# Cross-attention followed by a quantised ternary-weight gated squared-ReLU feed-forward layer

A Trainium2 kernel in raw Bass, and a series of changes to it. Each change is traced through the code, then its result is given.

The kernel runs an attention phase over 16 batches and then a feed-forward phase over 28 tiles of 128 tokens, with an instruction stream per engine and explicit semaphores. In the feed-forward phase the tensor engine fills gate and up products for four chunks of 512 columns into the two `gu` buffers. ScalarE applies Relu and Square, VectorE multiplies into `h` and finds its maximum, and ScalarE quantises `h` into `hq`. The tensor engine then transposes `hq` and computes the down product one tile later, and `residual` adds it to `xr`. Data hand-offs between engines use semaphores such as `hq_done` and `y_done`, while `vchain` with the Python-side count `done[0]` orders VectorE's own dependent instructions.

## The inputs

The reference program's inputs, by name, type and shape:

~~~text
x: float32 [16, 224, 512]
ctx_768: float32 [16, 750, 384]
L0_xattn_Wq: float32 [512, 512]
L0_xattn_Wk: float32 [512, 384]
L0_xattn_Wv: float32 [512, 384]
L0_xattn_Wo: float32 [512, 512]
L0_xattn_bo: float32 [512]
L0_ffn_w_gate: float32 [2048, 512]
L0_ffn_w_up: float32 [2048, 512]
L0_ffn_w_down: float32 [512, 2048]
~~~

## The kernel

This version passes the check below. Parts that the changes do not touch are left out, as marked.

~~~python
import concourse.bass as bass
from concourse import mybir
from contextlib import ExitStack
fp32 = mybir.dt.float32
fp32r = mybir.dt.float32r
fp16 = mybir.dt.float16
bf16 = mybir.dt.bfloat16
int32 = mybir.dt.int32
int8 = mybir.dt.int8
ALU = mybir.AluOpType
ACT = mybir.ActivationFunctionType
AX = mybir.AxisListType
B, LQ, D = 16, 224, 512
LK, DC = 750, 384
H, HD = 4, 128
FF = 2048
TOK = B * LQ
QT, QR = 2, LQ // 2
KT, KR = 6, LK // 6
KD, KC = D // 128, DC // 128
BANK = 512
CA = 376
ATT_SCALE = float(HD) ** -0.5
LN_EPS = 1e-5
Q_EPS = 1e-5
QMAX = 127.0
ROUND = 1536.0
GUESS = 1597463007.0
NEWTON = 3
PIECE = 1024
PIECES = D * FF // 128 // PIECE
AT_ONCE = 4
HALF = 3 * PIECES // AT_ONCE
PIECE_AFTER = [5, 25, 28, 29]
assert 2 * HALF < B - 1 and AT_ONCE == len(PIECE_AFTER)
ORDER = [("S", 0, 0), ("S", 0, 1), ("V", 0), ("S", 1, 0), ("S", 1, 1), ("V", 1), ("V", 2),
# ... lines 37 to 40 left out
NEXT = ("K", "XT", "Q")
FIRST = [u for u in ORDER if u[0] in NEXT]
LAST = [u for u in ORDER if u[0] not in NEXT]
SPLIT = ("V", "T", "PV", "K", "XT", "Q")
UNITS = len(ORDER)
SPLITS = sum(u[0] in SPLIT for u in ORDER)
SLOTS = 4
VCHAIN = 6
PCHAIN = 4 * NEWTON - 1
assert UNITS % SLOTS == 0
class Units:
    def __init__(self, order, b=None):
        self.order = order
        ahead = order is FIRST
        self.shift = -len(FIRST) % SLOTS if ahead else 0
        self.filled_before = 0 if ahead else b * UNITS + len(FIRST)
        self.split_before = 0 if ahead else b * SPLITS + len(FIRST)
        self.splits = [u for u in order if u[0] in SPLIT]
    def __iter__(self):
        return iter(enumerate(self.order))
    def slot(self, j):
        return (j + self.shift) % SLOTS
    def filled(self, j):
        return self.filled_before + j + 1
    def split(self, unit):
        return self.split_before + self.splits.index(unit) + 1
def head_tile(b, h, q):
    return b * H * QT + h * QT + q + 1
def attention(nc, x, kvT, wqT, wkT, wvT, woT, wffn, ident_d, x1_d, ternary, wmean):
    with ExitStack() as ctx:
        def sb(name, shape, dt=fp32):
            return ctx.enter_context(nc.sbuf_tensor("a_" + name, shape, dt))
        def sem(name):
            return ctx.enter_context(nc.semaphore("a_" + name))
# ... lines 75 to 114 left out
        psum = [ctx.enter_context(nc.psum_tensor(f"a_unit{i}", [128, 2 * BANK], fp32)) for i in range(SLOTS)]
# ... lines 116 to 145 left out
        WIDE = slice(BANK - CA, BANK - CA + LK)
        TR = slice(BANK - 3 * QR, BANK + 3 * QR)
        def over_batches(engine, batch, between=None):
            with engine.Fori(0, HALF) as b:
                batch(b, False, "sum")
            if between:
                between()
            with engine.Fori(HALF, 2 * HALF) as b:
                batch(b, False, "ternary")
            with engine.Fori(2 * HALF, B - 1) as b:
                batch(b, False, None)
            batch(B - 1, True, None)
        @block.sync
        def _(sp):
            sp.sem_inc(x1_stored, 16)
            names = list(weights)
            def load_weight(i):
                src, t = weights[names[i]]
                if i >= 2:
                    sp.wait_ge(w_lo_done, i - 1)
                sp.dma_start(w_stage[i % 2][:, 0:t, :], src.rearrange("(t p) n -> p t n", p=128))\
                  .then_inc(w_in[i % 2], 16)
            def load_stage(b):
                sp.dma_start(kv_stage[:], kvT[bass.ds(b, 1), :, :].rearrange("a (t p) n -> p (a t) n", p=128))\
                  .then_inc(stage_in, 16)
            def load_x(dst, b, signal):
                sp.dma_start(dst[:], x[bass.ds(b * LQ, LQ), :].rearrange("(t p) n -> p t n", p=QR))\
                  .then_inc(signal, 16)
            load_weight(0)
            load_stage(0)
            load_x(xln, 0, xln_in)
            load_weight(1)
            sp.dma_start(ident[:], ident_d).then_inc(const_in, 16)
            load_weight(2)
            load_weight(3)
            sp.wait_ge(w_lo_done, 4)
            def load_piece(b, k, pieces):
                if pieces:
                    sp.wait_ge(piece_used, AT_ONCE * b + k + 1)
                    n = AT_ONCE * (b - (0 if pieces == "sum" else HALF)) + k
                    sp.dma_start(piece[:, k % 2, :], wffn[bass.ds(n, 1), :, :].rearrange("a p n -> p (a n)"))\
                      .then_inc(piece_in[k % 2], 16)
            def batch(b, last, pieces):
                if not last:
                    sp.wait_ge(units_filled, Units(ORDER, b).filled(-1) - QT)
                    load_x(xln, b + 1, xln_in)
                load_piece(b, 0, pieces)
                if not last:
                    sp.wait_ge(kv_lo_done, b + 1)
                    load_stage(b + 1)
                load_piece(b, 1, pieces)
                sp.wait_ge(x1_stored, 16 * b + 16)
                load_x(xres, b, xres_in)
                load_piece(b, 2, pieces)
                load_piece(b, 3, pieces)
                sp.wait_ge(x1_done, QT * b + 2 * QT)
                sp.dma_start(x1_d[bass.ds(b * LQ, LQ), :].rearrange("(t p) n -> p t n", p=QR), xres[:])\
                  .then_inc(x1_stored, 16)
            over_batches(sp, batch)
            sp.wait_ge(x1_stored, 16 * B + 16)
        @block.gpsimd
        def _(pool):
            def load_hi(b):
                pool.dma_start(kv_hi[:], kvT[bass.ds(b, 1), :, :].rearrange("a (t p) n -> p (a t) n", p=128))\
                    .then_inc(kv_hi_in, 16)
            def newton(b):
                pool.wait_ge(guess_done, b + 1)
                for i in range(NEWTON):
                    steps = [lambda: nc.gpsimd.tensor_tensor(newt[:], rstd[:], rstd[:], ALU.mult),
                             lambda: nc.gpsimd.tensor_tensor(newt[:], newt[:], minus_half_var[:], ALU.mult),
                             lambda: nc.gpsimd.tensor_tensor(newt[:], newt[:], one_half[:], ALU.add),
                             lambda: nc.gpsimd.tensor_tensor(rstd[:], rstd[:], newt[:], ALU.mult)]
                    for k, step in enumerate(steps):
                        if 4 * i + k < PCHAIN:
                            step().then_inc(pchain, 1)
                            pool.wait_ge(pchain, PCHAIN * b + 4 * i + k + 1)
                        else:
                            step().then_inc(rstd_done, 1)
            def normalise(b, h, q):
                pool.wait_ge(rinv_done, head_tile(b, h, q))
                i = h * QT + q
                nc.gpsimd.tensor_tensor(probs[:, h % 2, q, :], probs[:, h % 2, q, :],
                                        rinv[:, i:i + 1].to_broadcast([QR, LK]), ALU.mult).then_inc(probs_done, 1)
            load_hi(0)
            nc.gpsimd.memset(one_half[:], 1.5).then_inc(one_half_set, 1)
            pool.wait_ge(one_half_set, 1)
            newton(0)
            def batch(b, last, pieces):
                for h in range(H):
                    for q in range(QT):
                        normalise(b, h, q)
                    if h == 1 and not last:
                        newton(b + 1)
                    if h == 0 and not last:
                        pool.wait_ge(units_filled, Units(ORDER, b).filled(ORDER.index(("V", 2))))
                        load_hi(b + 1)
            def add_sums():
                pool.wait_ge(piece_used, AT_ONCE * HALF + 2)
                nc.gpsimd.partition_all_reduce(allsums[:], sums[:], 128, bass.bass_isa.ReduceOp.add)\
                    .then_inc(allsums_done, 1)
            over_batches(pool, batch, between=add_sums)
# ... lines 247 to 264 left out
        @block.scalar
        def _(act):
            def split_weight(i):
                n = list(weights)[i]
                act.wait_ge(w_in[i % 2], 16 * (i // 2) + 16)
                nc.scalar.activation(w_hi[n][:], w_stage[i % 2][:, 0:weights[n][1], :], ACT.Copy)\
                    .then_inc(w_hi_done, 1)
            def batch(units, b):
                for j, u in units:
                    if b is None and u == ("XT", 0):
                        split_weight(1)
                    if u[0] == "S":
                        _, h, q = u
                        i = h * QT + q
                        act.wait_ge(max_done, head_tile(b, h, q))
                        nc.scalar.activation(probs[:, h % 2, q, :], psum[units.slot(j)][0:QR, WIDE], ACT.Exp,
                                             bias=negmax[:, i:i + 1], accum_out=rowsum[:, i:i + 1])\
                            .then_inc(exp_done, 1)
                    if u[0] in SPLIT:
                        src, hi, _, factor = copied(units.slot(j), *u)
                        act.wait_ge(units_filled, units.filled(j))
                        nc.scalar.activation(hi, src, ACT.Copy, scale=factor).then_inc(hi_done, 1)
            split_weight(0)
            batch(Units(FIRST), None)
            split_weight(2)
            split_weight(3)
            over_batches(act, lambda b, last, _: batch(Units(LAST if last else ORDER, b), b))
        @block.vector
        def _(dve):
            def split_weight(i):
                n = list(weights)[i]
                dve.wait_ge(w_hi_done, i + 1)
                nc.vector.tensor_tensor(w_lo[n][:], w_stage[i % 2][:, 0:weights[n][1], :],
                                        w_hi[n][:].bitcast(fp32), ALU.subtract).then_inc(w_lo_done, 1)
            def layernorm_stats(b):
                done = [VCHAIN * b]
                def link(*instructions):
                    for ins in instructions:
                        ins.then_inc(vchain, 1)
                        done[0] = done[0] + 1
                    dve.wait_ge(vchain, done[0])
                dve.wait_ge(xln_in, 16 * b + 16)
                for q in range(QT):
                    nc.vector.bn_stats(stats[:, q, :], xln[:, q, :]).then_inc(vchain, 1)
                done[0] = done[0] + QT
                dve.wait_ge(vchain, done[0])
                nc.vector.memset(half[:], 0.0)
                link(*[nc.vector.bn_aggr(meanvar[:, q, :], stats[:, q, :]) for q in range(QT)])
                link(nc.vector.tensor_scalar(vare[:], meanvar[:, :, 1], LN_EPS, None, ALU.add))
                link(nc.vector.tensor_scalar(half[:].bitcast(int32), vare[:].bitcast(int32), 1, None,
                                             ALU.arith_shift_right))
                nc.vector.tensor_scalar(minus_half_var[:], vare[:], -0.5, None, ALU.mult)
                nc.vector.tensor_scalar(rstd[:].bitcast(int32), half[:].bitcast(int32), -1.0, GUESS,
                                        ALU.mult, ALU.add).then_inc(guess_done, 1)
            def split_kv(b):
                dve.wait_ge(kv_hi_in, 16 * b + 16)
                dve.wait_ge(stage_in, 16 * b + 16)
                nc.vector.tensor_tensor(kv_lo[:], kv_stage[:], kv_hi[:].bitcast(fp32), ALU.subtract)\
                    .then_inc(kv_lo_done, 1)
            def use_piece(b, k, pieces):
# ... lines 325 to 330 left out
                else:
# ... lines 332 to 334 left out
                    ins = nc.vector.scalar_tensor_tensor(t, w, above_at[:, bass.ds(n, 1)], t,
                                                         ALU.is_gt, ALU.subtract)
                ins.then_inc(piece_used, 1)
            def weight_means():
                dve.wait_ge(allsums_done, 1)
# ... lines 340 to 345 left out
                for m in range(3):
                    at = slice(m * PIECES, (m + 1) * PIECES)
                    mean = wmean[:, m:m + 1].to_broadcast([128, PIECES])
                    nc.vector.tensor_scalar(above_at[:, at], mean, 0.5, None, ALU.mult).then_inc(wchain, 1)
                    nc.vector.tensor_scalar(below_at[:, at], mean, -0.5, None, ALU.mult).then_inc(wchain, 1)
                dve.wait_ge(wchain, 8)
            def layernorm_apply(b):
                dve.wait_ge(rstd_done, b + 1)
                for q in range(QT):
                    nc.vector.tensor_scalar(xln[:, q, :], xln[:, q, :], meanvar[:, q, 0:1], rstd[:, q:q + 1],
                                            ALU.subtract, ALU.mult).then_inc(xn_done, 1)
            def invert_sum(b, h, q):
                i = h * QT + q
                dve.wait_ge(exp_done, head_tile(b, h, q))
                nc.vector.reciprocal(rinv[:, i:i + 1], rowsum[:, i:i + 1]).then_inc(rinv_done, 1)
            def batch(units, b, last=False, pieces=None):
                for j, u in units:
# ... lines 363 to 373 left out
                    elif u[0] == "O":
# ... lines 375 to 378 left out
                        nc.vector.tensor_tensor(xres[:, q, :], psum[slot][0:QR, 0:D], xres[:, q, :], ALU.add)\
                            .then_inc(x1_done, 1)
                    else:
                        src, hi, lo, factor = copied(slot, *u)
                        dve.wait_ge(hi_done, units.split(u))
                        if factor == 1.0:
                            ins = nc.vector.tensor_tensor(lo, src, hi.bitcast(fp32), ALU.subtract)
                        else:
                            ins = nc.vector.scalar_tensor_tensor(lo, src, factor, hi.bitcast(fp32),
                                                                 ALU.mult, ALU.subtract)
                        ins.then_inc(lo_done, 1)
                    if j >= 2 and units.order[j - 2][0] == "S":
                        invert_sum(b, *units.order[j - 2][1:])
                    if u == ("V", 0) and not last:
                        layernorm_stats(b + 1)
                    if u == ("S", H - 1, QT - 1) and not last:
                        split_kv(b + 1)
                    if pieces and j in PIECE_AFTER:
                        use_piece(b, PIECE_AFTER.index(j), pieces)
            dve.sem_inc(x1_done, QT)
            dve.sem_inc(piece_used, 2)
            layernorm_stats(0)
            split_weight(0)
            split_kv(0)
            batch(Units(FIRST), None)
            split_weight(2)
            split_weight(3)
            over_batches(dve, lambda b, last, pieces: batch(Units(LAST if last else ORDER, b), b, last, pieces),
                         between=weight_means)
        @block.tensor
        def _(pe):
            def product(out, left, right, start, stop):
                pairs = ((left[1], right[0]), (left[0], right[1]), (left[0], right[0]))
                for n, (a, c) in enumerate(pairs):
                    last = nc.tensor.matmul(out, a, c, start=start and n == 0, stop=stop and n == 2)
                return last
            def both(hi, lo, *at):
                return hi[at], lo[at]
            def fill(slot, kind, *a):
                u = psum[slot]
                every = slice(None)
                if kind == "K":
                    head = slice(a[0] * HD, (a[0] + 1) * HD)
                    for lo_col, n in ((0, CA), (CA, LK - CA)):
                        for k in range(KC):
                            last = product(u[:, BANK - CA + lo_col:BANK - CA + lo_col + n],
                                           both(w_hi["K"], w_lo["K"], every, k, head),
                                           both(kv_hi, kv_lo, every, k, slice(lo_col, lo_col + n)),
                                           k == 0, k == KC - 1)
                if kind == "V":
                    for t in range(2):
                        rows = slice((2 * a[0] + t) * KR, (2 * a[0] + t + 1) * KR)
                        for k in range(KC):
                            last = product(u[0:KR, t * BANK:(t + 1) * BANK],
                                           both(kv_hi, kv_lo, every, k, rows),
                                           both(w_hi["V"], w_lo["V"], every, k, every), k == 0, k == KC - 1)
# ... lines 435 to 438 left out
                if kind == "Q":
                    for h in range(H):
                        at = (h // 2) * BANK + (h % 2) * LQ
                        for k in range(KD):
                            last = product(u[:, at:at + LQ].rearrange("p (t n) -> p t n", t=QT),
                                           both(w_hi["Q"], w_lo["Q"], every, k, slice(h * HD, (h + 1) * HD)),
                                           both(xt_hi, xt_lo, every, every, k, every), k == 0, k == KD - 1)
                if kind == "S":
                    h, q = a
                    for lo_col, n in ((0, CA), (CA, LK - CA)):
                        last = product(u[0:QR, BANK - CA + lo_col:BANK - CA + lo_col + n],
                                       both(q_hi, q_lo, every, h, slice(q * QR, (q + 1) * QR)),
                                       both(k_hi, k_lo, every, h, slice(lo_col, lo_col + n)), True, True)
                if kind == "T":
                    h, q = a
                    for t in range(KT):
                        at = TR.start + t * QR
                        last = nc.tensor.transpose(u[0:KR, at:at + QR], probs[:, h % 2, q, t * KR:(t + 1) * KR],
                                                   ident[0:QR, 0:QR])
                if kind == "PV":
                    for t in range(KT):
                        last = product(u[:, 0:LQ].rearrange("p (t n) -> p t n", t=QT),
                                       both(v_hi, v_lo, every, t, slice(a[0] * HD, (a[0] + 1) * HD)),
                                       both(pt_hi, pt_lo, every, every, t, every), t == 0, t == KT - 1)
                if kind == "O":
                    for h in range(H):
                        last = product(u[0:QR, 0:D], both(c_hi, c_lo, every, h, slice(a[0] * QR, (a[0] + 1) * QR)),
                                       both(w_hi["O"], w_lo["O"], every, h, every), h == 0, h == H - 1)
                last.then_inc(units_filled, 1)
            def wait_operands(units, b, j, kind, *a):
                following = 0 if b is None else b + 1
                if kind == "K" and a[0] == 0:
                    pe.wait_ge(kv_lo_done, following + 1)
                if kind == "XT":
                    pe.wait_ge(xn_done, QT * following + a[0] + 1)
                if kind == "Q" and b is None:
                    pe.wait_ge(w_lo_done, 2)
                if kind == "O" and a[0] == 0:
                    pe.wait_ge(w_lo_done, 4)
                if kind == "Q":
                    pe.wait_ge(lo_done, units.split(("XT", QT - 1)))
                if kind == "S" and j == 0:
                    pe.wait_ge(lo_done, units.split_before)
                if kind == "T":
                    pe.wait_ge(probs_done, head_tile(b, *a))
                if kind == "PV":
                    pe.wait_ge(lo_done, units.split(("T", a[0], QT - 1)))
                if kind == "O" and a[0] == 0:
                    pe.wait_ge(lo_done, units.split(("PV", H - 1)))
            def wait_slot(units, b, j):
                if j >= SLOTS:
                    u = units.order[j - SLOTS]
                    if u[0] == "S":
                        pe.wait_ge(exp_done, head_tile(b, *u[1:]))
                    elif u[0] == "O":
                        pe.wait_ge(x1_done, QT * b + u[1] + 1 + QT)
                    else:
                        pe.wait_ge(lo_done, units.split(u))
                elif b is not None and j >= SLOTS - QT:
                    pe.wait_ge(x1_done, QT * b + j - (SLOTS - QT) + 1)
            def batch(units, b):
                for j, u in units:
                    wait_operands(units, b, j, *u)
                    wait_slot(units, b, j)
                    fill(units.slot(j), *u)
            pe.wait_ge(w_lo_done, 1)
            pe.wait_ge(const_in, 16)
            batch(Units(FIRST), None)
            pe.wait_ge(w_lo_done, 3)
            over_batches(pe, lambda b, last, _: batch(Units(LAST if last else ORDER, b), b))
TILES = TOK // 128
CHUNKS = FF // BANK
FT = FF // 128
STATS_LINKS = 4
LINKS = 20
def feed_forward(nc, x1_d, bo, ternary, wmean, ident16_d, out):
    with ExitStack() as ctx:
        def sb(name, shape, dt=fp32):
            return ctx.enter_context(nc.sbuf_tensor("f_" + name, shape, dt))
        def sem(name):
            return ctx.enter_context(nc.semaphore("f_" + name))
        def ps(name, shape, dt=fp32):
            return ctx.enter_context(nc.psum_tensor("f_" + name, shape, dt))
        w = [sb(n, [128, PIECES, PIECE], bf16) for n in ("gate", "up", "down_w")]
        gate, up, down_w = (z[:, :, :] for z in w)
        wg, wu = (z.rearrange("p (t c) n -> p t (c n)", t=KD) for z in (gate, up))
        wd = down_w.rearrange("p t (c n) -> p (t c) n", n=D)
        bias = sb("bias", [128, D])
        gate2up = sb("gate2up", [128, 1])
        down_q = sb("down_q", [128, 1])
        ident = sb("ident", [128, 128], fp16)
        xl = sb("xl", [128, D])
        xr = sb("xr", [128, D])
        stats = sb("stats", [128, 6])
        mv = sb("mv", [128, 2])
        vare, half, rstd, newt = (sb(n, [128, 1]) for n in ("vare", "half", "rstd", "newt"))
        minus_half_var = sb("minus_half_var", [128, 1])
        one_half = sb("one_half", [128, 1])
        xmax, xclip, xrec, xscale, xstep, xcube = (sb(n, [128, 1]) for n in
                                                  ("xmax", "xclip", "xrec", "xscale", "xstep", "xcube"))
        hfac = sb("hfac", [128, 1])
        hmax3 = sb("hmax3", [128, CHUNKS - 1])
        hbound = sb("hbound", [128, 2])
        hclip, hrec, hscale = (sb(n, [128, 1]) for n in ("hclip", "hrec", "hscale"))
        ystep = sb("ystep", [128, 1])
        xq = sb("xq", [128, D], fp16)
        xqT = sb("xqT", [128, KD, 128], bf16)
        r = sb("r", [128, CHUNKS, BANK])
        h = sb("h", [128, FF])
        hq = sb("hq", [128, FF], fp16)
        hqT = sb("hqT", [128, FT, 128], bf16)
        gu = [ps(f"gu{i}", [128, 2, BANK]) for i in range(2)]
        hT = [ps(f"hT{i}", [128, FT // 2, 128], fp16) for i in range(2)]
        down = ps("down", [128, D])
        xT = ps("xT", [128, KD, 128], fp16)
        const_in = sem("const_in")
# ... lines 555 to 563 left out
        pchain = sem("pchain")
        vchain = sem("vchain")
        xq_done = sem("xq_done")
        xT_filled = sem("xT_filled")
# ... lines 568 to 572 left out
        h_done = sem("h_done")
        hscale_done = sem("hscale_done")
        hq_done = sem("hq_done")
        hT_filled = sem("hT_filled")
        hqT_done = sem("hqT_done")
# ... lines 578 to 581 left out
        def over_tiles(engine, step):
            step(0, True, 2)
            with engine.Fori(1, TILES - 2) as i:
                step(i, False, 2)
            step(TILES - 2, False, 1)
            step(TILES - 1, False, 0)
        @block.sync
        def _(sp):
            def load_xl(i):
                sp.dma_start(xl[:], x1_d[bass.ds(i * 128, 128), :]).then_inc(xl_in, 16)
            def load_xr(i):
                sp.wait_ge(y_stored, 16 * i + 16)
                sp.dma_start(xr[:], x1_d[bass.ds(i * 128, 128), :]).then_inc(xr_in, 16)
            def store(i):
                sp.wait_ge(y_done, i + 2)
                sp.dma_start(out[bass.ds(i * 128, 128), :], xr[:]).then_inc(y_stored, 16)
            sp.sem_inc(y_stored, 16)
            load_xl(0)
            sp.dma_start(bias[:], bo.to_broadcast([128, D])).then_inc(const_in, 16)
            sp.dma_start(ident[:], ident16_d).then_inc(const_in, 16)
            sp.wait_ge(xq_done, 1)
            load_xl(1)
            def step(i, first, left):
                if not first:
                    load_xr(i - 1)
                if left == 2:
                    sp.wait_ge(xq_done, i + 2)
                    load_xl(i + 2)
                if not first:
                    store(i - 1)
            over_tiles(sp, step)
            load_xr(TILES - 1)
            store(TILES - 1)
            sp.wait_ge(y_stored, 16 * TILES + 16)
        @block.gpsimd
        def _(pool):
            nc.gpsimd.memset(one_half[:], 1.5).then_inc(one_half_set, 1)
            pool.wait_ge(one_half_set, 1)
            def newton(i):
                pool.wait_ge(guess_done, i + 1)
                for n in range(NEWTON):
                    steps = [lambda: nc.gpsimd.tensor_tensor(newt[:], rstd[:], rstd[:], ALU.mult),
                             lambda: nc.gpsimd.tensor_tensor(newt[:], newt[:], minus_half_var[:], ALU.mult),
                             lambda: nc.gpsimd.tensor_tensor(newt[:], newt[:], one_half[:], ALU.add),
                             lambda: nc.gpsimd.tensor_tensor(rstd[:], rstd[:], newt[:], ALU.mult)]
                    for k, s in enumerate(steps):
                        if 4 * n + k < PCHAIN:
                            s().then_inc(pchain, 1)
                            pool.wait_ge(pchain, PCHAIN * i + 4 * n + k + 1)
                        else:
                            s().then_inc(rstd_done, 1)
            def add_bias(x1, arrived, signal, i):
                pool.wait_ge(arrived, 16 * i + 16)
                nc.gpsimd.tensor_tensor(x1[:], x1[:], bias[:], ALU.add).then_inc(signal, 1)
            pool.wait_ge(const_in, 32)
            add_bias(xl, xl_in, xl_biased, 0)
            newton(0)
            add_bias(xl, xl_in, xl_biased, 1)
            def step(i, first, left):
                if left:
                    newton(i + 1)
                if not first:
                    add_bias(xr, xr_in, xr_biased, i - 1)
                if left == 2:
                    add_bias(xl, xl_in, xl_biased, i + 2)
            over_tiles(pool, step)
            add_bias(xr, xr_in, xr_biased, TILES - 1)
        @block.scalar
        def _(act):
            def copy_xT(i):
                act.wait_ge(xT_filled, i + 1)
                nc.scalar.activation(xqT[:], xT[:], ACT.Copy, bias=-ROUND).then_inc(xqT_done, 1)
            def copy_hT(i):
                for n in range(2):
                    act.wait_ge(hT_filled, 2 * i + n + 1)
                    nc.scalar.activation(hqT[:, n * FT // 2:(n + 1) * FT // 2, :], hT[n][:], ACT.Copy, bias=-ROUND)\
                        .then_inc(hqT_done, 1)
            def convert(m):
                nc.scalar.activation(w[m][:], ternary[:, m * PIECES:(m + 1) * PIECES, :], ACT.Copy)\
                    .then_inc(w_ready[m], 1)
            def quantise_h(i, n):
                if n == 0:
                    act.wait_ge(hscale_done, i + 1)
                half_h = slice(n * FF // 2, (n + 1) * FF // 2)
                nc.scalar.activation(hq[:, half_h], h[:, half_h], ACT.Copy, bias=ROUND, scale=hscale[:])\
                    .then_inc(hq_done, 1)
            convert(1)
            copy_xT(0)
            def step(i, first, left):
                for c in range(CHUNKS):
                    if c == CHUNKS - 1 and not first:
                        copy_hT(i - 1)
                    act.wait_ge(gate_filled, CHUNKS * i + c + 1)
                    if not first:
                        act.wait_ge(h_done, CHUNKS * (i - 1) + c + 1)
                    nc.scalar.activation(r[:, c, :], gu[c % 2][:, 0, :], ACT.Relu).then_inc(relu_done, 1)
                    if c < 2 and not first:
                        quantise_h(i - 1, c)
                    act.wait_ge(relu_done, CHUNKS * i + c + 1)
                    nc.scalar.activation(r[:, c, :], r[:, c, :], ACT.Square).then_inc(square_done, 1)
                if left:
                    copy_xT(i + 1)
            over_tiles(act, step)
            for n in range(2):
                quantise_h(TILES - 1, n)
            copy_hT(TILES - 1)
        @block.vector
        def _(dve):
            done = [0]
            def link(ins, sem_=wchain):
                ins.then_inc(sem_, 1)
                done[0] = done[0] + 1
                dve.wait_ge(sem_, done[0])
            def mark(ins):
                ins.then_inc(vchain, 1)
                done[0] = done[0] + 1
            def layernorm_stats(i):
                dve.wait_ge(xl_biased, i + 1)
                nc.vector.bn_stats(stats[:], xl[:]).then_inc(vchain, 1)
                done[0] = done[0] + 1
                dve.wait_ge(vchain, done[0])
                nc.vector.memset(half[:], 0.0)
                link(nc.vector.bn_aggr(mv[:], stats[:]), vchain)
                link(nc.vector.tensor_scalar(vare[:], mv[:, 1:2], LN_EPS, None, ALU.add), vchain)
                link(nc.vector.tensor_scalar(half[:].bitcast(int32), vare[:].bitcast(int32), 1, None,
                                             ALU.arith_shift_right), vchain)
                nc.vector.tensor_scalar(minus_half_var[:], vare[:], -0.5, None, ALU.mult)
                nc.vector.tensor_scalar(rstd[:].bitcast(int32), half[:].bitcast(int32), -1.0, GUESS,
                                        ALU.mult, ALU.add).then_inc(guess_done, 1)
            def quantise_x(i, odd):
                dve.wait_ge(rstd_done, i + 1)
                link(nc.vector.tensor_scalar(xl[:], xl[:], mv[:, 0:1], rstd[:], ALU.subtract, ALU.mult), vchain)
                link(nc.vector.tensor_reduce(xmax[:], xl[:], AX.X, ALU.max, apply_absolute_value=True), vchain)
                link(nc.vector.tensor_scalar(xclip[:], xmax[:], Q_EPS, None, ALU.max), vchain)
                mark(nc.vector.tensor_scalar(xstep[:], xclip[:], 1.0 / QMAX, None, ALU.mult))
                link(nc.vector.reciprocal(xrec[:], xclip[:]), vchain)
                mark(nc.vector.tensor_scalar(xcube[:], xstep[:], xstep[:], xstep[:], ALU.mult, ALU.mult))
                link(nc.vector.tensor_scalar(xscale[:], xrec[:], QMAX, None, ALU.mult), vchain)
                nc.vector.tensor_scalar(xq[:], xl[:], xscale[:], ROUND, ALU.mult, ALU.add).then_inc(xq_done, 1)
            link(nc.vector.tensor_scalar(gate2up[:], wmean[:, 0:1], wmean[:, 0:1], wmean[:, 1:2], ALU.mult, ALU.mult))
            link(nc.vector.tensor_scalar(down_q[:], wmean[:, 2:3], 1.0 / QMAX, None, ALU.mult))
            done[0] = 0
            nc.vector.tensor_copy(w[0][:], ternary[:, 0:PIECES, :]).then_inc(w_ready[0], 1)
            layernorm_stats(0)
            quantise_x(0, 0)
            nc.vector.tensor_copy(w[2][:], ternary[:, 2 * PIECES:, :]).then_inc(w_ready[2], 1)
            layernorm_stats(1)
            ahead = done[0]
            dve.sem_inc(y_done, 1)
            def output_step(i):
                dve.wait_ge(y_done, i + 1)
                mark(nc.vector.tensor_scalar(ystep[:], hclip[:], down_q[:], None, ALU.mult))
            def residual(i):
                dve.wait_ge(down_filled, i + 1)
                dve.wait_ge(xr_biased, i + 1)
                nc.vector.scalar_tensor_tensor(xr[:], down[:], ystep[:], xr[:], ALU.mult, ALU.add)\
                    .then_inc(y_done, 1)
            def step(i, first, left):
                done[0] = ahead + (0 if first else (i - 1) * LINKS + FIRST_LINKS[0])
                if left == 0:
                    done[0] -= STATS_LINKS
                start = done[0]
                for c in range(CHUNKS):
                    if c == 1:
                        if not first:
                            output_step(i - 1)
                        mark(nc.vector.tensor_scalar(hfac[:], xcube[:], gate2up[:], None, ALU.mult))
                    if c == 2 and left:
                        quantise_x(i + 1, None)
                    dve.wait_ge(square_done, CHUNKS * i + c + 1)
                    dve.wait_ge(up_filled, CHUNKS * i + c + 1)
                    nc.vector.tensor_tensor(h[:, c * BANK:(c + 1) * BANK], gu[c % 2][:, 1, :], r[:, c, :],
                                            ALU.mult).then_inc(h_done, 1)
                    if c == 3:
                        dve.wait_ge(vchain, done[0])
                        mark(nc.vector.tensor_scalar(hbound[:, 1:2], hmax3[:, 1:2], hfac[:], hbound[:, 0:1],
                                                     ALU.mult, ALU.max))
                    if c >= 1:
                        dve.wait_ge(h_done, CHUNKS * i + c + 1)
                        part = h[:, (c if c > 1 else 0) * BANK:(c + 1) * BANK]
                        ins = nc.vector.tensor_reduce(hmax3[:, c - 1:c], part, AX.X, ALU.max,
                                                      apply_absolute_value=True)
                    if c == 1:
                        link(ins, vchain)
                        mark(nc.vector.tensor_scalar(hbound[:, 0:1], hmax3[:, 0:1], hfac[:], Q_EPS, ALU.mult, ALU.max))
                    elif c == 2:
                        mark(ins)
                    elif c == 3:
                        link(ins, vchain)
                link(nc.vector.tensor_scalar(hclip[:], hmax3[:, 2:3], hfac[:], hbound[:, 1:2], ALU.mult, ALU.max), vchain)
                link(nc.vector.reciprocal(hrec[:], hclip[:]), vchain)
                nc.vector.tensor_scalar(hscale[:], hrec[:], hfac[:], QMAX, ALU.mult, ALU.mult)\
                    .then_inc(hscale_done, 1)
                if not first:
                    residual(i - 1)
                if left == 2:
                    layernorm_stats(i + 2)
                return done[0] - start
            FIRST_LINKS = [0]
            FIRST_LINKS[0] = step(0, True, 2)
            assert FIRST_LINKS[0] + 1 == LINKS, FIRST_LINKS
            with dve.Fori(1, TILES - 2) as i:
                step(i, False, 2)
            step(TILES - 2, False, 1)
            step(TILES - 1, False, 0)
            output_step(TILES - 1)
            dve.wait_ge(vchain, done[0])
            residual(TILES - 1)
        @block.tensor
        def _(pe):
            def transpose_x(i):
                pe.wait_ge(xq_done, i + 1)
                for k in range(KD):
                    last = nc.tensor.transpose(xT[:, k, :], xq[:, k * 128:(k + 1) * 128], ident[:])
                last.then_inc(xT_filled, 1)
            def transpose_h(i):
                for n in range(2):
                    pe.wait_ge(hq_done, 2 * i + n + 1)
                    for t in range(FT // 2):
                        at = (n * FT // 2 + t) * 128
                        last = nc.tensor.transpose(hT[n][:, t, :], hq[:, at:at + 128], ident[:])
                    last.then_inc(hT_filled, 1)
            def down_half(i, n):
                pe.wait_ge(hqT_done, 2 * i + n + 1)
                if n == 0:
                    pe.wait_ge(y_done, i + 1)
                for t in range(n * FT // 2, (n + 1) * FT // 2):
                    last = nc.tensor.matmul(down[:], hqT[:, t, :], wd[:, t, :], start=t == 0, stop=t == FT - 1)
                if n == 1:
                    last.then_inc(down_filled, 1)
            pe.wait_ge(const_in, 32)
            transpose_x(0)
            for m in range(3):
                pe.wait_ge(w_ready[m], 1)
            def step(i, first, left):
                pe.wait_ge(xqT_done, i + 1)
                for c in range(CHUNKS):
                    if c == CHUNKS - 1 and not first:
                        transpose_h(i - 1)
                    for n, (side, used, filled) in enumerate(((wg, relu_done, gate_filled),
                                                              (wu, h_done, up_filled))):
                        if not first or c >= 2:
                            pe.wait_ge(used, CHUNKS * i + c - 1)
                        for k in range(KD):
                            ins = nc.tensor.matmul(gu[c % 2][:, n, :], xqT[:, k, :],
                                                   side[:, k, c * BANK:(c + 1) * BANK],
                                                   start=k == 0, stop=k == KD - 1)
                        ins.then_inc(filled, 1)
                if not first:
                    down_half(i - 1, 0)
                if left:
                    transpose_x(i + 1)
                if not first:
                    down_half(i - 1, 1)
            over_tiles(pe, step)
            transpose_h(TILES - 1)
            down_half(TILES - 1, 0)
            down_half(TILES - 1, 1)
def kernel(x, ctx_768, L0_xattn_Wq, L0_xattn_Wk, L0_xattn_Wv, L0_xattn_Wo, L0_xattn_bo,
           L0_ffn_w_gate, L0_ffn_w_up, L0_ffn_w_down):
# ... lines 842 to 844 left out
    def pieces(a):
        a = np.asarray(a).T
        a = a.reshape(a.shape[0] // 128, 128, a.shape[1]).transpose(1, 0, 2)
        return a.reshape(128, PIECES, PIECE).transpose(1, 0, 2)
    def turned(a):
        return np.ascontiguousarray(np.asarray(a).T)
# ... lines 851 to 860 left out
    t = {n: nc.dram_tensor(n, a.shape, mybir.dt.from_np(a.dtype), kind="ExternalInput").ap()
         for n, a in arrays.items()}
    x1 = nc.dram_tensor("x1", (TOK, D), fp32, kind="Internal").ap()
    out = nc.dram_tensor("out_y", (TOK, D), fp32, kind="ExternalOutput").ap()
    with ExitStack() as ctx:
        ternary = ctx.enter_context(nc.sbuf_tensor("ternary", [128, 3 * PIECES, PIECE], int8))
        wmean = ctx.enter_context(nc.sbuf_tensor("wmean", [128, 3], fp32))
# ... lines 868 to 873 left out
~~~

## The check

Each version is built for the chip and then run in the instruction-level simulator with its race detector on. The run must end, and the outputs must be finite and agree with the reference within bounds. A version can fail by a data race (a PSUM bank conflict among them), a semaphore race, a deadlock, NaN or inf, wrong values, a read of memory that it has not written, or a refusal by the build. The simulator fills memory that was never written with NaN and refuses most reads of bytes that still belong to an earlier tile.

## Change 1, to the kernel above

~~~diff
--- before.py
+++ after.py
@@ -772,10 +772,10 @@
                 link(nc.vector.reciprocal(hrec[:], hclip[:]), vchain)
                 nc.vector.tensor_scalar(hscale[:], hrec[:], hfac[:], QMAX, ALU.mult, ALU.mult)\
                     .then_inc(hscale_done, 1)
+                if left == 2:
+                    layernorm_stats(i + 2)
                 if not first:
                     residual(i - 1)
-                if left == 2:
-                    layernorm_stats(i + 2)
                 return done[0] - start
             FIRST_LINKS = [0]
             FIRST_LINKS[0] = step(0, True, 2)
@@ -785,7 +785,6 @@
             step(TILES - 2, False, 1)
             step(TILES - 1, False, 0)
             output_step(TILES - 1)
-            dve.wait_ge(vchain, done[0])
             residual(TILES - 1)
         @block.tensor
         def _(pe):
~~~

The change calls `layernorm_stats(i + 2)` before `residual(i - 1)` in each vector step, and drops the wait on `vchain` ahead of the last `residual`. Two things are to be checked: whether `xl_biased` can reach the count that `layernorm_stats(i + 2)` awaits without `residual(i - 1)` having run, and whether the write of `ystep` by `output_step(TILES - 1)` is complete before `residual(TILES - 1)` reads it.

`layernorm_stats(i + 2)` awaits `xl_biased` of i + 3, raised by the Pool's bias add for tile i + 2 in its step i. Ahead of that add stand `newton(i + 1)`, fed by statistics issued a step earlier, and the `xr` bias add for tile i - 1. That load waits for `y_stored` of 16 * i, hence for `y_done` of i, which `residual(i - 2)` raised in step i - 1. `load_xl(i + 2)` waits for `xq_done` of i + 2, raised at chunk 2 of step i. No chain contains `residual(i - 1)`, so the new order cannot block.

Inside a step, `link` calls after `output_step(i - 1)` await counts that include its `mark`. After the last step, `output_step(TILES - 1)` marks its write of `ystep` and nothing awaits that increment. `residual(TILES - 1)` waits only on `down_filled` and `xr_biased`, which depend on VectorE work no later than `residual(TILES - 2)`, issued before the write. The Trainium skill ("VectorE: DVE Perf Modes") says program order does not make a same-engine read-after-write safe, so the read of `ystep` races its write.

Verdict: it fails with a data race.

Result: the version failed with a data race.

~~~text
RaceCondition: Single-core race (core 0)
READ(f_ystep) without proper synchronization with prior op WRITE(f_ystep) which is DVE instruction #1759, but this READ is only synchronized with DVE instructions through #1758.
Prior Instruction I-4655 : DVE TensorScalarPtr wait:S[f_y_done]>=28 out=[dt.float32@f_ystep_set:[[1, 128], [1, 1]]] in=[dt.float32@f_hclip_set:[[1, 128], [1, 1]], dt.float32@f_down_q_set:[[1, 128], [1, 1]]] op0=AluOpType.mult reverse0=False op1=AluOpType.bypass reverse1=False apply_transpose=False is_tensor_scalar_addr=False is_scalar_tensor_tensor=False is_tensor_tensor_scan=False negate_second_output=False  update:S[f_vchain]++1
[cut]
~~~

## Change 2, to the kernel above

This one passes the check and is taken as given; a later change starts from it.

~~~diff
--- before.py
+++ after.py
@@ -510,7 +510,7 @@
 CHUNKS = FF // BANK
 FT = FF // 128
 STATS_LINKS = 4
-LINKS = 20
+LINKS = 16
 def feed_forward(nc, x1_d, bo, ternary, wmean, ident16_d, out):
     with ExitStack() as ctx:
         def sb(name, shape, dt=fp32):
@@ -538,8 +538,7 @@
                                                   ("xmax", "xclip", "xrec", "xscale", "xstep", "xcube"))
         hfac = sb("hfac", [128, 1])
         hmax3 = sb("hmax3", [128, CHUNKS - 1])
-        hbound = sb("hbound", [128, 2])
-        hclip, hrec, hscale = (sb(n, [128, 1]) for n in ("hclip", "hrec", "hscale"))
+        hmax, hclip, hrec, hscale = (sb(n, [128, 1]) for n in ("hmax", "hclip", "hrec", "hscale"))
         ystep = sb("ystep", [128, 1])
         xq = sb("xq", [128, D], fp16)
         xqT = sb("xqT", [128, KD, 128], bf16)
@@ -692,9 +691,6 @@
                 ins.then_inc(sem_, 1)
                 done[0] = done[0] + 1
                 dve.wait_ge(sem_, done[0])
-            def mark(ins):
-                ins.then_inc(vchain, 1)
-                done[0] = done[0] + 1
             def layernorm_stats(i):
                 dve.wait_ge(xl_biased, i + 1)
                 nc.vector.bn_stats(stats[:], xl[:]).then_inc(vchain, 1)
@@ -713,11 +709,11 @@
                 link(nc.vector.tensor_scalar(xl[:], xl[:], mv[:, 0:1], rstd[:], ALU.subtract, ALU.mult), vchain)
                 link(nc.vector.tensor_reduce(xmax[:], xl[:], AX.X, ALU.max, apply_absolute_value=True), vchain)
                 link(nc.vector.tensor_scalar(xclip[:], xmax[:], Q_EPS, None, ALU.max), vchain)
-                mark(nc.vector.tensor_scalar(xstep[:], xclip[:], 1.0 / QMAX, None, ALU.mult))
                 link(nc.vector.reciprocal(xrec[:], xclip[:]), vchain)
-                mark(nc.vector.tensor_scalar(xcube[:], xstep[:], xstep[:], xstep[:], ALU.mult, ALU.mult))
                 link(nc.vector.tensor_scalar(xscale[:], xrec[:], QMAX, None, ALU.mult), vchain)
                 nc.vector.tensor_scalar(xq[:], xl[:], xscale[:], ROUND, ALU.mult, ALU.add).then_inc(xq_done, 1)
+                link(nc.vector.tensor_scalar(xstep[:], xclip[:], 1.0 / QMAX, None, ALU.mult), vchain)
+                link(nc.vector.tensor_scalar(xcube[:], xstep[:], xstep[:], xstep[:], ALU.mult, ALU.mult), vchain)
             link(nc.vector.tensor_scalar(gate2up[:], wmean[:, 0:1], wmean[:, 0:1], wmean[:, 1:2], ALU.mult, ALU.mult))
             link(nc.vector.tensor_scalar(down_q[:], wmean[:, 2:3], 1.0 / QMAX, None, ALU.mult))
             done[0] = 0
@@ -730,7 +726,7 @@
             dve.sem_inc(y_done, 1)
             def output_step(i):
                 dve.wait_ge(y_done, i + 1)
-                mark(nc.vector.tensor_scalar(ystep[:], hclip[:], down_q[:], None, ALU.mult))
+                link(nc.vector.tensor_scalar(ystep[:], hclip[:], down_q[:], None, ALU.mult), vchain)
             def residual(i):
                 dve.wait_ge(down_filled, i + 1)
                 dve.wait_ge(xr_biased, i + 1)
@@ -745,37 +741,28 @@
                     if c == 1:
                         if not first:
                             output_step(i - 1)
-                        mark(nc.vector.tensor_scalar(hfac[:], xcube[:], gate2up[:], None, ALU.mult))
+                        nc.vector.tensor_scalar(hfac[:], xcube[:], gate2up[:], None, ALU.mult)
                     if c == 2 and left:
                         quantise_x(i + 1, None)
                     dve.wait_ge(square_done, CHUNKS * i + c + 1)
                     dve.wait_ge(up_filled, CHUNKS * i + c + 1)
                     nc.vector.tensor_tensor(h[:, c * BANK:(c + 1) * BANK], gu[c % 2][:, 1, :], r[:, c, :],
                                             ALU.mult).then_inc(h_done, 1)
-                    if c == 3:
-                        dve.wait_ge(vchain, done[0])
-                        mark(nc.vector.tensor_scalar(hbound[:, 1:2], hmax3[:, 1:2], hfac[:], hbound[:, 0:1],
-                                                     ALU.mult, ALU.max))
                     if c >= 1:
                         dve.wait_ge(h_done, CHUNKS * i + c + 1)
                         part = h[:, (c if c > 1 else 0) * BANK:(c + 1) * BANK]
                         ins = nc.vector.tensor_reduce(hmax3[:, c - 1:c], part, AX.X, ALU.max,
                                                       apply_absolute_value=True)
-                    if c == 1:
-                        link(ins, vchain)
-                        mark(nc.vector.tensor_scalar(hbound[:, 0:1], hmax3[:, 0:1], hfac[:], Q_EPS, ALU.mult, ALU.max))
-                    elif c == 2:
-                        mark(ins)
-                    elif c == 3:
-                        link(ins, vchain)
-                link(nc.vector.tensor_scalar(hclip[:], hmax3[:, 2:3], hfac[:], hbound[:, 1:2], ALU.mult, ALU.max), vchain)
+                link(ins, vchain)
+                link(nc.vector.tensor_reduce(hmax[:], hmax3[:], AX.X, ALU.max), vchain)
+                link(nc.vector.tensor_scalar(hclip[:], hmax[:], hfac[:], Q_EPS, ALU.mult, ALU.max), vchain)
                 link(nc.vector.reciprocal(hrec[:], hclip[:]), vchain)
                 nc.vector.tensor_scalar(hscale[:], hrec[:], hfac[:], QMAX, ALU.mult, ALU.mult)\
                     .then_inc(hscale_done, 1)
+                if left == 2:
+                    layernorm_stats(i + 2)
                 if not first:
                     residual(i - 1)
-                if left == 2:
-                    layernorm_stats(i + 2)
                 return done[0] - start
             FIRST_LINKS = [0]
             FIRST_LINKS[0] = step(0, True, 2)
@@ -785,7 +772,6 @@
             step(TILES - 2, False, 1)
             step(TILES - 1, False, 0)
             output_step(TILES - 1)
-            dve.wait_ge(vchain, done[0])
             residual(TILES - 1)
         @block.tensor
         def _(pe):
~~~

## Change 3, on top of change 2

~~~diff
--- before.py
+++ after.py
@@ -509,8 +509,7 @@
 TILES = TOK // 128
 CHUNKS = FF // BANK
 FT = FF // 128
-STATS_LINKS = 4
-LINKS = 16
+LINKS = 17
 def feed_forward(nc, x1_d, bo, ternary, wmean, ident16_d, out):
     with ExitStack() as ctx:
         def sb(name, shape, dt=fp32):
@@ -536,8 +535,8 @@
         one_half = sb("one_half", [128, 1])
         xmax, xclip, xrec, xscale, xstep, xcube = (sb(n, [128, 1]) for n in
                                                   ("xmax", "xclip", "xrec", "xscale", "xstep", "xcube"))
-        hfac = sb("hfac", [128, 1])
-        hmax3 = sb("hmax3", [128, CHUNKS - 1])
+        hfac = sb("hfac", [128, 2])
+        hmax2 = sb("hmax2", [128, 2])
         hmax, hclip, hrec, hscale = (sb(n, [128, 1]) for n in ("hmax", "hclip", "hrec", "hscale"))
         ystep = sb("ystep", [128, 1])
         xq = sb("xq", [128, D], fp16)
@@ -658,31 +657,27 @@
             def convert(m):
                 nc.scalar.activation(w[m][:], ternary[:, m * PIECES:(m + 1) * PIECES, :], ACT.Copy)\
                     .then_inc(w_ready[m], 1)
-            def quantise_h(i, n):
-                if n == 0:
-                    act.wait_ge(hscale_done, i + 1)
-                half_h = slice(n * FF // 2, (n + 1) * FF // 2)
-                nc.scalar.activation(hq[:, half_h], h[:, half_h], ACT.Copy, bias=ROUND, scale=hscale[:])\
-                    .then_inc(hq_done, 1)
+            def quantise_h(i):
+                act.wait_ge(hscale_done, i + 1)
+                nc.scalar.activation(hq[:], h[:], ACT.Copy, bias=ROUND, scale=hscale[:]).then_inc(hq_done, 1)
             convert(1)
             copy_xT(0)
             def step(i, first, left):
+                if not first:
+                    quantise_h(i - 1)
                 for c in range(CHUNKS):
-                    if c == CHUNKS - 1 and not first:
+                    if c == 2 and not first:
                         copy_hT(i - 1)
                     act.wait_ge(gate_filled, CHUNKS * i + c + 1)
                     if not first:
                         act.wait_ge(h_done, CHUNKS * (i - 1) + c + 1)
                     nc.scalar.activation(r[:, c, :], gu[c % 2][:, 0, :], ACT.Relu).then_inc(relu_done, 1)
-                    if c < 2 and not first:
-                        quantise_h(i - 1, c)
                     act.wait_ge(relu_done, CHUNKS * i + c + 1)
                     nc.scalar.activation(r[:, c, :], r[:, c, :], ACT.Square).then_inc(square_done, 1)
                 if left:
                     copy_xT(i + 1)
             over_tiles(act, step)
-            for n in range(2):
-                quantise_h(TILES - 1, n)
+            quantise_h(TILES - 1)
             copy_hT(TILES - 1)
         @block.vector
         def _(dve):
@@ -721,7 +716,6 @@
             layernorm_stats(0)
             quantise_x(0, 0)
             nc.vector.tensor_copy(w[2][:], ternary[:, 2 * PIECES:, :]).then_inc(w_ready[2], 1)
-            layernorm_stats(1)
             ahead = done[0]
             dve.sem_inc(y_done, 1)
             def output_step(i):
@@ -734,33 +728,31 @@
                     .then_inc(y_done, 1)
             def step(i, first, left):
                 done[0] = ahead + (0 if first else (i - 1) * LINKS + FIRST_LINKS[0])
-                if left == 0:
-                    done[0] -= STATS_LINKS
                 start = done[0]
+                if not first:
+                    output_step(i - 1)
+                link(nc.vector.tensor_scalar(hfac[:, 0:1], xcube[:], gate2up[:], None, ALU.mult), vchain)
+                if left:
+                    layernorm_stats(i + 1)
                 for c in range(CHUNKS):
-                    if c == 1:
-                        if not first:
-                            output_step(i - 1)
-                        nc.vector.tensor_scalar(hfac[:], xcube[:], gate2up[:], None, ALU.mult)
                     if c == 2 and left:
                         quantise_x(i + 1, None)
                     dve.wait_ge(square_done, CHUNKS * i + c + 1)
                     dve.wait_ge(up_filled, CHUNKS * i + c + 1)
                     nc.vector.tensor_tensor(h[:, c * BANK:(c + 1) * BANK], gu[c % 2][:, 1, :], r[:, c, :],
                                             ALU.mult).then_inc(h_done, 1)
-                    if c >= 1:
+                    if c >= CHUNKS - 2:
                         dve.wait_ge(h_done, CHUNKS * i + c + 1)
-                        part = h[:, (c if c > 1 else 0) * BANK:(c + 1) * BANK]
-                        ins = nc.vector.tensor_reduce(hmax3[:, c - 1:c], part, AX.X, ALU.max,
+                        part = h[:, :(c + 1) * BANK] if c == CHUNKS - 2 else h[:, c * BANK:]
+                        at = c - (CHUNKS - 2)
+                        ins = nc.vector.tensor_reduce(hmax2[:, at:at + 1], part, AX.X, ALU.max,
                                                       apply_absolute_value=True)
                 link(ins, vchain)
-                link(nc.vector.tensor_reduce(hmax[:], hmax3[:], AX.X, ALU.max), vchain)
-                link(nc.vector.tensor_scalar(hclip[:], hmax[:], hfac[:], Q_EPS, ALU.mult, ALU.max), vchain)
+                link(nc.vector.tensor_reduce(hmax[:], hmax2[:], AX.X, ALU.max), vchain)
+                link(nc.vector.tensor_scalar(hclip[:], hmax[:], hfac[:, 0:1], Q_EPS, ALU.mult, ALU.max), vchain)
                 link(nc.vector.reciprocal(hrec[:], hclip[:]), vchain)
-                nc.vector.tensor_scalar(hscale[:], hrec[:], hfac[:], QMAX, ALU.mult, ALU.mult)\
+                nc.vector.tensor_scalar(hscale[:], hrec[:], hfac[:, 0:1], QMAX, ALU.mult, ALU.mult)\
                     .then_inc(hscale_done, 1)
-                if left == 2:
-                    layernorm_stats(i + 2)
                 if not first:
                     residual(i - 1)
                 return done[0] - start
@@ -781,8 +773,8 @@
                     last = nc.tensor.transpose(xT[:, k, :], xq[:, k * 128:(k + 1) * 128], ident[:])
                 last.then_inc(xT_filled, 1)
             def transpose_h(i):
+                pe.wait_ge(hq_done, i + 1)
                 for n in range(2):
-                    pe.wait_ge(hq_done, 2 * i + n + 1)
                     for t in range(FT // 2):
                         at = (n * FT // 2 + t) * 128
                         last = nc.tensor.transpose(hT[n][:, t, :], hq[:, at:at + 128], ident[:])
@@ -802,7 +794,7 @@
             def step(i, first, left):
                 pe.wait_ge(xqT_done, i + 1)
                 for c in range(CHUNKS):
-                    if c == CHUNKS - 1 and not first:
+                    if c == 2 and not first:
                         transpose_h(i - 1)
                     for n, (side, used, filled) in enumerate(((wg, relu_done, gate_filled),
                                                               (wu, h_done, up_filled))):
~~~

The change quantises `h` in one instruction, moves `layernorm_stats(i + 1)` to the start of the step, moves `transpose_h` and `copy_hT` to the third chunk, and reduces into `hmax2`. Two things are to be checked: whether `LINKS` of 17 without `STATS_LINKS` matches the `vchain` increments of every step, and whether `quantise_h` has finished reading `h` before the next tile overwrites it.

`ahead` is 4 + 7 = 11. Step 0 links `hfac` once, the statistics four times, `quantise_x` seven times, and the last reduction, `hmax`, `hclip` and `hrec` once each: 16, one below `LINKS`. Steps 1 to 26 all have `left` nonzero, so each runs statistics and adds `output_step`: 17. The true count before the last step is 11 + 16 + 26 * 17 = 469, and `done[0]` is computed from the same three terms.

`quantise_h(i - 1)` opens ScalarE's step i. VectorE's first write of `h` for tile i awaits `square_done` of 4 * i + 1, raised by a Square queued behind it. The Trainium skill ("PSUM — Partial Sum Buffer") states that ScalarE's queue is strict FIFO, so `h` has been read by then. `hq_done` rises once per tile, and `transpose_h(i - 1)` awaits i. `quantise_h(i - 1)` itself awaits only `hscale_done` of i, from the previous vector step. At chunk 2 both `transpose_h` and `copy_hT` come before the gate product and its Relu, so the two queues agree in order and no circle forms there. `layernorm_stats(i + 1)` awaits `xl_biased` of i + 2, from the Pool's step i - 1 (for step 0, from before its loop), whose waits reach back no later than VectorE's step i - 1. The `hmax2` column written at chunk 2 stands ahead of the last reduction, which `link` awaits before `hmax` reads it.

Verdict: it passes the check.

Result: the version passed the check.

## Change 4, on top of change 3

~~~diff
--- before.py
+++ after.py
@@ -666,7 +666,7 @@
                 if not first:
                     quantise_h(i - 1)
                 for c in range(CHUNKS):
-                    if c == 2 and not first:
+                    if c == CHUNKS - 1 and not first:
                         copy_hT(i - 1)
                     act.wait_ge(gate_filled, CHUNKS * i + c + 1)
                     if not first:
@@ -716,6 +716,7 @@
             layernorm_stats(0)
             quantise_x(0, 0)
             nc.vector.tensor_copy(w[2][:], ternary[:, 2 * PIECES:, :]).then_inc(w_ready[2], 1)
+            layernorm_stats(1)
             ahead = done[0]
             dve.sem_inc(y_done, 1)
             def output_step(i):
@@ -732,8 +733,6 @@
                 if not first:
                     output_step(i - 1)
                 link(nc.vector.tensor_scalar(hfac[:, 0:1], xcube[:], gate2up[:], None, ALU.mult), vchain)
-                if left:
-                    layernorm_stats(i + 1)
                 for c in range(CHUNKS):
                     if c == 2 and left:
                         quantise_x(i + 1, None)
@@ -753,6 +752,8 @@
                 link(nc.vector.reciprocal(hrec[:], hclip[:]), vchain)
                 nc.vector.tensor_scalar(hscale[:], hrec[:], hfac[:, 0:1], QMAX, ALU.mult, ALU.mult)\
                     .then_inc(hscale_done, 1)
+                if left == 2:
+                    layernorm_stats(i + 2)
                 if not first:
                     residual(i - 1)
                 return done[0] - start
@@ -794,7 +795,7 @@
             def step(i, first, left):
                 pe.wait_ge(xqT_done, i + 1)
                 for c in range(CHUNKS):
-                    if c == 2 and not first:
+                    if c == CHUNKS - 1 and not first:
                         transpose_h(i - 1)
                     for n, (side, used, filled) in enumerate(((wg, relu_done, gate_filled),
                                                               (wu, h_done, up_filled))):
~~~

The change moves `copy_hT` and `transpose_h` to the last chunk, and computes layer-norm statistics two tiles ahead at the step's end, with `layernorm_stats(1)` before the loop. Two things are to be checked: whether `transpose_h` and `copy_hT` at the last chunk wait only on work that can already proceed, and whether `done[0]` equals the true `vchain` count when the last step starts.

`transpose_h(i - 1)` awaits `hq_done` of i, raised by `quantise_h(i - 1)` at the start of ScalarE's step i, which needs `hscale_done` of i from the previous vector step. Ahead of it the tensor engine's chunk 2 products need `relu_done` and `h_done` of 4 * i + 1, both from chunk 0. `copy_hT(i - 1)` stands behind ScalarE's chunks 0 to 2, whose gate products precede the transposes. Given a vector engine that reaches chunk 0, these waits can proceed.

`ahead` is 4 + 7 + 4 = 15. Step 0 issues 1 + 7 + 4 + 4 = 16, and steps 1 to 25 issue 17 each. Step 26 has `left` of 1, skips `layernorm_stats` and issues 13, so the true count is 15 + 16 + 425 + 13 = 469. The last step starts `done[0]` at 15 + 26 * 17 + 16 = 473. Its `output_step` raises `vchain` to 470, while its `link` awaits 474. Only later VectorE instructions could raise `vchain` further, and they stand behind this wait. No `h` follows, so the tensor engine stops at chunk 2, `transpose_h(TILES - 2)` is never reached and ScalarE stops in `copy_hT(TILES - 2)`.

Verdict: it deadlocks.

Result: the version deadlocked.

~~~text
DeadlockException: Deadlock detected!
simulate(): machine quiescent with 44 timeline(s) still parked — deadlock:
  core 0 I-4037: parked on SemWait { wait: SyncWait { sync_type: semaphore, id: 158, ant_name: Some("f_y_done"), wait_mode: sem_ge_imm, wait_value: Some(28), wait_reg: None }, receive_overhead_ns: 0 }
  core 0 I-4204: parked on SemWait { wait: SyncWait { sync_type: semaphore, id: 139, ant_name: Some("f_xr_in"), wait_mode: sem_ge_imm, wait_value: Some(448), wait_reg: None }, receive_overhead_ns: 35 }
  core 0 I-4339: parked on SemWait { wait: SyncWait { sync_type: semaphore, id: 155, ant_name: Some("f_hT_filled"), wait_mode: sem_ge_imm, wait_value: Some(53), wait_reg: None }, receive_overhead_ns: 8 }
[cut]
~~~

## Change 5, on top of change 3

~~~diff
--- before.py
+++ after.py
@@ -509,6 +509,7 @@
 TILES = TOK // 128
 CHUNKS = FF // BANK
 FT = FF // 128
+STATS_LINKS = 4
 LINKS = 17
 def feed_forward(nc, x1_d, bo, ternary, wmean, ident16_d, out):
     with ExitStack() as ctx:
@@ -657,16 +658,19 @@
             def convert(m):
                 nc.scalar.activation(w[m][:], ternary[:, m * PIECES:(m + 1) * PIECES, :], ACT.Copy)\
                     .then_inc(w_ready[m], 1)
-            def quantise_h(i):
-                act.wait_ge(hscale_done, i + 1)
-                nc.scalar.activation(hq[:], h[:], ACT.Copy, bias=ROUND, scale=hscale[:]).then_inc(hq_done, 1)
+            def quantise_h(i, n):
+                if n == 0:
+                    act.wait_ge(hscale_done, i + 1)
+                half_h = slice(n * FF // 2, (n + 1) * FF // 2)
+                nc.scalar.activation(hq[:, half_h], h[:, half_h], ACT.Copy, bias=ROUND, scale=hscale[:])\
+                    .then_inc(hq_done, 1)
             convert(1)
             copy_xT(0)
             def step(i, first, left):
-                if not first:
-                    quantise_h(i - 1)
                 for c in range(CHUNKS):
-                    if c == 2 and not first:
+                    if c < 2 and not first:
+                        quantise_h(i - 1, c)
+                    if c == CHUNKS - 1 and not first:
                         copy_hT(i - 1)
                     act.wait_ge(gate_filled, CHUNKS * i + c + 1)
                     if not first:
@@ -677,7 +681,8 @@
                 if left:
                     copy_xT(i + 1)
             over_tiles(act, step)
-            quantise_h(TILES - 1)
+            for n in range(2):
+                quantise_h(TILES - 1, n)
             copy_hT(TILES - 1)
         @block.vector
         def _(dve):
@@ -716,6 +721,7 @@
             layernorm_stats(0)
             quantise_x(0, 0)
             nc.vector.tensor_copy(w[2][:], ternary[:, 2 * PIECES:, :]).then_inc(w_ready[2], 1)
+            layernorm_stats(1)
             ahead = done[0]
             dve.sem_inc(y_done, 1)
             def output_step(i):
@@ -728,12 +734,12 @@
                     .then_inc(y_done, 1)
             def step(i, first, left):
                 done[0] = ahead + (0 if first else (i - 1) * LINKS + FIRST_LINKS[0])
+                if left == 0:
+                    done[0] -= STATS_LINKS
                 start = done[0]
                 if not first:
                     output_step(i - 1)
                 link(nc.vector.tensor_scalar(hfac[:, 0:1], xcube[:], gate2up[:], None, ALU.mult), vchain)
-                if left:
-                    layernorm_stats(i + 1)
                 for c in range(CHUNKS):
                     if c == 2 and left:
                         quantise_x(i + 1, None)
@@ -753,6 +759,8 @@
                 link(nc.vector.reciprocal(hrec[:], hclip[:]), vchain)
                 nc.vector.tensor_scalar(hscale[:], hrec[:], hfac[:, 0:1], QMAX, ALU.mult, ALU.mult)\
                     .then_inc(hscale_done, 1)
+                if left == 2:
+                    layernorm_stats(i + 2)
                 if not first:
                     residual(i - 1)
                 return done[0] - start
@@ -794,7 +802,7 @@
             def step(i, first, left):
                 pe.wait_ge(xqT_done, i + 1)
                 for c in range(CHUNKS):
-                    if c == 2 and not first:
+                    if c == CHUNKS - 1 and not first:
                         transpose_h(i - 1)
                     for n, (side, used, filled) in enumerate(((wg, relu_done, gate_filled),
                                                               (wu, h_done, up_filled))):
~~~

The change splits `quantise_h` into two halves, moves `transpose_h` and `copy_hT` to the last chunk, and runs `layernorm_stats` two tiles ahead with a `STATS_LINKS` correction. Two things are to be checked: whether `done[0]` equals the true `vchain` count when the last step starts, and whether the `hq_done` wait in `transpose_h` covers both halves of `hq` for its tile.

`ahead` is 4 + 7 + 4 = 15, step 0 issues 16, steps 1 to 25 issue 17 each and step 26, without statistics, 13: a true count of 469. The last step computes 15 + 26 * 17 + 16 - 4 = 469, so the `vchain` waits hold.

`quantise_h` now raises `hq_done` twice per tile, once per half, so both halves of tile i are written at 2 * i + 2. `transpose_h` still executes `pe.wait_ge(hq_done, i + 1)` once. For tile 0 it awaits 1, which covers only `hq[:, 0:1024]`, and for later tiles the threshold lags further.

Nothing else covers the second half. In step 1 ScalarE's order is first half, Relu and Square of chunk 0, second half, Relu of chunk 1. The tensor engine's chunk 2 products await `relu_done` and `h_done` of 5, which reach back only to the chunk 0 Square. `transpose_h(0)` comes before the chunk 3 wait on `relu_done` of 6. Its n = 1 transposes, into `hT[1]`, therefore read `hq` columns from 1024 on with no order against the ScalarE write issued right after that Square: a data race.

Verdict: it fails with a data race.

Result: the version failed with a data race.

~~~text
RaceCondition: Single-core race (core 0)
READ(f_hq) without proper synchronization with prior op WRITE(f_hq) which is Activation instruction #499, but this READ is only synchronized with Activation instructions through #498.
Prior Instruction I-4250 : ACT Activation out=[dt.float16@f_hq_set+1024:[[2048, 128], [1, 1024]]] in=[dt.float32@f_h_set+1024:[[2048, 128], [1, 1024]], 1536, dt.float32@f_hscale_set:[[1, 128], [1, 1]], 0] func=ActivationFunctionType.Copy  update:S[f_hq_done]++1
Current Instruction I-4771 :  PE Matmult out=[dt.float16@f_hT1_set:[[1024, 128], [1, 128]]] in=[dt.float16@f_ident_set:[[128, 128], [1, 128]], dt.float16@f_hq_set+1024:[[2048, 128], [1, 128]]] start_tensor_calc=True stop_tensor_calc=True is_transpose=True tile_size=(128, 128) tile_position=(0, 0) 
~~~

## Change 6, on top of change 3

~~~diff
--- before.py
+++ after.py
@@ -666,7 +666,7 @@
                 if not first:
                     quantise_h(i - 1)
                 for c in range(CHUNKS):
-                    if c == 2 and not first:
+                    if c == CHUNKS - 1 and not first:
                         copy_hT(i - 1)
                     act.wait_ge(gate_filled, CHUNKS * i + c + 1)
                     if not first:
@@ -716,6 +716,7 @@
             layernorm_stats(0)
             quantise_x(0, 0)
             nc.vector.tensor_copy(w[2][:], ternary[:, 2 * PIECES:, :]).then_inc(w_ready[2], 1)
+            layernorm_stats(1)
             ahead = done[0]
             dve.sem_inc(y_done, 1)
             def output_step(i):
@@ -732,8 +733,6 @@
                 if not first:
                     output_step(i - 1)
                 link(nc.vector.tensor_scalar(hfac[:, 0:1], xcube[:], gate2up[:], None, ALU.mult), vchain)
-                if left:
-                    layernorm_stats(i + 1)
                 for c in range(CHUNKS):
                     if c == 2 and left:
                         quantise_x(i + 1, None)
@@ -753,6 +752,8 @@
                 link(nc.vector.reciprocal(hrec[:], hclip[:]), vchain)
                 nc.vector.tensor_scalar(hscale[:], hrec[:], hfac[:, 0:1], QMAX, ALU.mult, ALU.mult)\
                     .then_inc(hscale_done, 1)
+                if left == 2:
+                    layernorm_stats(i + 2)
                 if not first:
                     residual(i - 1)
                 return done[0] - start
@@ -773,8 +774,8 @@
                     last = nc.tensor.transpose(xT[:, k, :], xq[:, k * 128:(k + 1) * 128], ident[:])
                 last.then_inc(xT_filled, 1)
             def transpose_h(i):
-                pe.wait_ge(hq_done, i + 1)
                 for n in range(2):
+                    pe.wait_ge(hq_done, 2 * i + n + 1)
                     for t in range(FT // 2):
                         at = (n * FT // 2 + t) * 128
                         last = nc.tensor.transpose(hT[n][:, t, :], hq[:, at:at + 128], ident[:])
@@ -794,7 +795,7 @@
             def step(i, first, left):
                 pe.wait_ge(xqT_done, i + 1)
                 for c in range(CHUNKS):
-                    if c == 2 and not first:
+                    if c == CHUNKS - 1 and not first:
                         transpose_h(i - 1)
                     for n, (side, used, filled) in enumerate(((wg, relu_done, gate_filled),
                                                               (wu, h_done, up_filled))):
~~~

The change moves `transpose_h` and `copy_hT` to the last chunk, makes `transpose_h` wait on `hq_done` per half, and runs `layernorm_stats` two tiles ahead at the step's end. Two things are to be checked: whether `quantise_h` raises `hq_done` to `2 * i + n + 1` by the time `transpose_h` needs it, and whether `done[0]` equals the true `vchain` count when the last step starts.

`quantise_h` is one instruction with one `hq_done` increment, so the count after tile i is i + 1. `transpose_h` now awaits `2 * i + n + 1`. For tile 0, in step 1, n = 0 awaits 1, which `quantise_h(0)` supplies, and `hT_filled` rises to 1. Then n = 1 awaits 2, which only `quantise_h(1)` can supply.

`quantise_h(1)` opens ScalarE's step 2. ScalarE is still in step 1 at chunk 3, where `copy_hT(0)` awaits `hT_filled` of 2, raised only after the n = 1 transposes. The tensor engine waits for ScalarE and ScalarE for the tensor engine. VectorE is held too: chunk 3 awaits `square_done` of 8, queued behind `copy_hT(0)`, so `hscale_done` never reaches 2 either.

`done[0]` is also wrong later. Step 26 skips statistics, so the true count entering the last step is 15 + 16 + 25 * 17 + 13 = 469, against a computed 15 + 26 * 17 + 16 = 473. That second fault is not met first, because the machine stops on the loop's first trip, at step 1.

Verdict: it deadlocks.

Result: the version deadlocked.

~~~text
DeadlockException: Deadlock detected!
simulate(): machine quiescent with 23 timeline(s) still parked — deadlock:
  core 0 I-4027: parked on SemWait { wait: SyncWait { sync_type: semaphore, id: 158, ant_name: Some("f_y_done"), wait_mode: sem_ge_reg, wait_value: None, wait_reg: Some("SP_tmp_4024") }, receive_overhead_ns: 0 }
  core 0 I-4110: parked on SemWait { wait: SyncWait { sync_type: semaphore, id: 141, ant_name: Some("f_guess_done"), wait_mode: sem_ge_reg, wait_value: None, wait_reg: Some("Pool_tmp_4107") }, receive_overhead_ns: 35 }
  core 0 I-4277: parked on SemWait { wait: SyncWait { sync_type: semaphore, id: 155, ant_name: Some("f_hT_filled"), wait_mode: sem_ge_reg, wait_value: None, wait_reg: Some("Activation_tmp_4274") }, receive_overhead_ns: 8 }
[cut]
~~~
